# A change to a kernel

A Trainium2 kernel in raw Bass. Each change is traced through the code before it is run; then its result is given, and at the end why.

## The inputs

From the reference program:

~~~python
kernel_name = 'mk_decoder_postln_d2_seqx_r8_881eb0'
~~~

The reference program's inputs, by name, type and shape:

~~~text
x: float32 [4, 512, 128]
ctx_1024: float32 [4, 77, 128]
L0_attn_w_q: float32 [16, 128, 64]
L0_attn_w_k: float32 [16, 128, 64]
L0_attn_w_v: float32 [16, 128, 64]
L0_attn_w_o: float32 [1024, 128]
L0_xattn_wq: float32 [128, 128]
L0_xattn_bq: float32 [128]
L0_xattn_wk: float32 [128, 128]
L0_xattn_bk: float32 [128]
L0_xattn_wv: float32 [128, 128]
L0_xattn_bv: float32 [128]
L0_xattn_wo: float32 [128, 128]
L0_xattn_bo: float32 [128]
L0_ffn_auxfree_bias: float32 [8]
L0_ffn_router_w: float32 [8, 128]
L0_ffn_w1: float32 [8, 128, 128]
L0_ffn_w2: float32 [8, 128, 128]
L1_attn_W_q: float32 [128, 128]
L1_attn_b_q: float32 [128]
L1_attn_W_k: float32 [128, 128]
L1_attn_b_k: float32 [128]
L1_attn_W_v: float32 [128, 128]
L1_attn_b_v: float32 [128]
L1_attn_W_o: float32 [128, 128]
L1_attn_b_o: float32 [128]
L1_xattn_Wq: float32 [128, 1024]
L1_xattn_Wkv: float32 [128, 2048]
L1_xattn_Wo: float32 [1024, 128]
L1_xattn_ln1_w: float32 [128]
L1_xattn_ln1_b: float32 [128]
L1_xattn_ln2_w: float32 [128]
L1_xattn_ln2_b: float32 [128]
L1_ffn_up: float32 [8, 256, 128]
L1_ffn_gate: float32 [8, 256, 128]
L1_ffn_down: float32 [8, 128, 256]
L1_ffn_router: float32 [8, 128]
L1_ffn_w_up_s: float32 [256, 128]
L1_ffn_w_gate_s: float32 [256, 128]
L1_ffn_w_down_s: float32 [128, 256]
~~~

## The kernel

This version passes the check below. Parts that the changes do not touch are left out, as marked.

~~~python
from contextlib import ExitStack
import concourse.bass as bass
from concourse import mybir
F32 = mybir.dt.float32
F32R = mybir.dt.float32r
U32 = mybir.dt.uint32
ALU = mybir.AluOpType
ACT = mybir.ActivationFunctionType
AX = mybir.AxisListType.X
P = 128
BATCH = 4
T = 512
TT = T // P
CTX = 77
HEADS = 16
DH = 64
INNER = HEADS * DH
NC = INNER // P
DB = P // HEADS
EXP = 8
HID = 256
KEYS = T + CTX
KPAD = 592
KPIECE = KPAD // 2
TILES = HEADS * TT
CPAD = CTX + 1
EPS = 1e-5
TH = T // HEADS
QK_IN = 16 * 4 * 5
def build(nc, a):
    with ExitStack() as ctx:
        def sb(name, shape, dt=F32):
            return ctx.enter_context(nc.sbuf_tensor(name, shape, dt))
        def sem(name):
            return ctx.enter_context(nc.semaphore(name))
        signals = []
        def sig(name):
            signals.append(sem(name))
            return signals[-1]
        def sigs(tag, names):
            return {n: sig(f"{n}_{tag}") for n in names.split()}
        ps = ctx.enter_context(nc.psum_tensor("ps", [P, 8, 512], F32))
        pair = [ps[:, 2 * i:2 * i + 2, :].rearrange("p b c -> p (b c)") for i in range(3)]
        OB, YB = ps[:, 6, :], ps[:, 7, :]
# ... lines 45 to 47 left out
        G = {n: (sb(f"g{n}_h", [P, HEADS, P], F32R), sb(f"g{n}_l", [P, HEADS, P], F32R)) for n in "AE"}
# ... lines 49 to 55 left out
        rows_w = {n: sb(n, [P, w]) for n, w in (("bvB", P), ("boB", P), ("boD", P), ("biasC", EXP))}
        x_in, c_in, cz, cT = sb("x_in", [P, TT, P]), sb("c_in", [P, P]), sb("cz", [P, P]), sb("cT", [P, CTX])
        x0, x1, res = sb("x0", [P, TT, P]), sb("x1", [P, TT, P]), sb("res", [P, TT, P])
        keyh, keyl, key32 = sb("keyh", [P, KPAD], F32R), sb("keyl", [P, KPAD], F32R), sb("key32", [P, KPAD])
        xh, xl = keyh[:, 0:T], keyl[:, 0:T]
        stats, mv, veps, rstd = sb("stats", [P, TT, 6]), sb("mv", [P, TT, 2]), sb("veps", [P, TT]), sb("rstd", [P, TT])
        negm, sums, rec, diag = (sb(n, [P, TILES]) for n in ("negm", "sums", "rec", "diag"))
        lg, biased, top, idxf, oh1, oh2, tmp, comb = (sb(n, [P, TT, EXP]) for n in
                                                      ("lg", "biased", "top", "idxf", "oh1", "oh2", "tmp", "comb"))
        idx = sb("idx", [P, TT, 8], U32)
        gl, gm, gs, gr = sb("gl", [P, TT, 2]), sb("gm", [P, TT]), sb("gs", [P, TT]), sb("gr", [P, TT])
        AW, RW = 13056, 8192
        arena, arena_r = sb("arena", [P, AW]), sb("arena_r", [P, RW], F32R)
        def parts(base, *widths):
            at, out = 0, []
            for w in widths:
                out.append(base[:, at:at + w])
                at += w
            assert at <= base.shape[1], at
            return out
        raw = parts(arena, *[h.shape[1] for h, _ in split_w.values()], *[HEADS * P] * 4)
        raw_qk = [r.rearrange("p (h d) -> p h d", h=HEADS) for r in raw[len(split_w):]]
        V, *rest = parts(arena, 5 * INNER, *[T] * (NC - 1), *[KEYS] * 3, *[5 * P] * 4)
        V = V.rearrange("p (k n) -> p k n", k=5)
        ZT = rest[0:NC - 1] + [res[:].rearrange("p t d -> p (t d)")]
        pr, ptf = rest[NC - 1:NC + 2] + [key32[:, 0:KEYS]], rest[NC + 2:]
        pt = [v.rearrange("p (k q) -> p k q", k=5) for v in ptf]
        xT_in = arena[:, 5 * INNER:5 * INNER + T]
        ys = parts(arena_r, *[T] * 8)
        y_h, y_l = ys[0:4], ys[4:8]
        _, kb_h, kb_l = parts(arena_r, 8 * T, HEADS * CPAD, HEADS * CPAD)
        qb_h, qb_l = ys[0:2]
        kb = [v.rearrange("p (h j) -> p h j", h=HEADS) for v in (kb_h, kb_l)]
        k32, khB, klB = parts(x0[:].rearrange("p t d -> p (t d)"), CTX, CTX, CTX)
        v_b = x1[0:CTX].rearrange("p t d -> p (t d)")[:, 0:HEADS * (DB + 1)].rearrange("p (h d) -> p h d", h=HEADS)
        q32, aoB, aoT, xb, *pb = parts(arena, *[T] * 4, *[8 * CTX] * 4, *[8 * P] * 2)
        pb, pbtf = pb[0:4], pb[4:6]
        pb = [v.rearrange("p (h j) -> p h j", h=8) for v in pb]
        pbt = [v.rearrange("p (h q) -> p h q", h=8) for v in pbtf]
        h0, h1, silu0, silu1 = parts(arena, 2 * T, 2 * T, T, T)
        ht = [v.rearrange("p (c t) -> p c t", c=2) for v in (h0, h1)]
        silu = [silu0, silu1]
        QW = HEADS * P
        qk_parts = parts(arena_r, QW, QW, QW, QW)
        qs = [v.rearrange("p (c t) -> p c t", c=HEADS) for v in qk_parts[0:2]]
        ks = [v.rearrange("p (e c t) -> p e c t", e=4, c=HEADS) for v in qk_parts[2:4]]
        ex0, ex1, dg, qd, kd, vT, ovT, rr, *qk_hl = parts(arena, 4 * 640, 4 * 640, 4 * P, T, T, T, T, 4 * T, T, T, T, T)
        ex, dg, rr = [ex0, ex1], dg.rearrange("p (i q) -> p i q", i=4), rr.rearrange("p (i t) -> p i t", i=4)
        qk_scratch = nc.dram_tensor("qk_scratch", [4, P, T], F32, kind="Internal").ap()
        w_in, w_hi, w_lo = sem("weights_in"), sem("weights_hi"), sem("weights_lo")
        g_mm, g_hi, g_lo, const_ok = sem("g_product"), sem("g_hi"), sem("g_lo"), sem("constants_set")
        loaded, stored = sig("batch_loaded"), sig("out_stored")
        vstep = sig("vector_step")
        var_ok, rstd_ok, xn_ok = sig("variance_ready"), sig("rstd_ready"), sig("x_ready")
        xt_mm, xh_ok, xl_ok = sig("xT_product"), sig("xT_hi"), sig("xT_lo")
        key_ok = sig("keys_scaled")
        att = {n: sigs(n, "v_mm v_act v_dve y_mm y_hi y_lo score negmax prob norm tr pt pv z proj")
               for n in "AE"}
        B_ = sigs("B", "kv ksplit kb v q_mm q score sub prob tr pt pv ao aot_mm aot resid proj")
        C_ = sigs("C", "route gin gexp up act down acc")
        D_ = sigs("D", "zero qkv split scratch qk0 qk1 qk2 qk3 score negmax prob mask dsum r spread ov proj")
        F_ = sigs("F", "route up silu h down acc")
        loads = [(ident[:], a["ident"]), (tok_eye[:], a["tok_eye"]), (spread[:], a["spread"]),
                 (head_mask[:], a["head_mask"]), (expert_no[:], a["expert_no"])]
        loads += [(raw_qk[i][0:DH], a[n]) for i, n in enumerate(("wqA", "wkA", "wqE", "wkE"))]
        loads += [(raw[i], a[n]) for i, n in enumerate(split_w)]
        loads += [(t[:], a[n]) for n, t in plain_w.items()]
        loads += [(bqB[:], a["bqB"]), (bkB[:], a["bkB"]), (bD[:], a["bD"]), (lnE[:], a["lnE"])]
        loads += [(t[:], a[n].partition_broadcast(P)) for n, t in rows_w.items()]
        W_ALL = 16 * len(loads)
        def head_and_rows(i):
            return 2 * (i // (2 * TT)) + i % 2, i % (2 * TT) // 2
        setup = ctx.enter_context(ExitStack())
        block = setup.enter_context(nc.Block())
        @block.sync
        def _(sp):
            for dst, src in loads:
                sp.dma_start(dst, src).then_inc(w_in, 16)
        @block.gpsimd
        def _(pool):
            nc.gpsimd.memset(neg_half[:], -0.5).then_inc(const_ok, 1)
        @block.tensor
        def _(pe):
            pe.wait_ge(w_in, W_ALL)
            for i, n in enumerate("AE"):
                for h in range(HEADS):
                    pe.matmul(ps[:, 4 * i + h // 4, P * (h % 4):P * (h % 4) + P], raw_qk[2 * i][0:DH, h], raw_qk[2 * i + 1][0:DH, h],
                              start=True, stop=True).then_inc(g_mm, 1)
        @block.scalar
        def _(act):
            act.wait_ge(w_in, W_ALL)
            for (h, _), r in zip(split_w.values(), raw):
                nc.scalar.copy(h[:], r).then_inc(w_hi, 1)
            for i, n in enumerate("AE"):
                act.wait_ge(g_mm, HEADS * (i + 1))
                nc.scalar.mul(G[n][0][:].rearrange("p (b h) d -> p b (h d)", b=4), ps[:, 4 * i:4 * i + 4, :], DH ** -0.5
                              ).then_inc(g_hi, 1)
        @block.vector
        def _(dve):
            dve.wait_ge(w_in, W_ALL)
            nc.vector.memset(key32[:, KEYS:KPAD], 0.0).then_inc(const_ok, 1)
            for i, ((h, l), r) in enumerate(zip(split_w.values(), raw)):
                dve.wait_ge(w_hi, i + 1)
                nc.vector.tensor_tensor(l[:], r, h[:].bitcast(F32), ALU.subtract).then_inc(w_lo, 1)
            for i, n in enumerate("AE"):
                dve.wait_ge(g_hi, i + 1)
                for c in range(4):
                    g = [x[:, 4 * c:4 * c + 4, :].rearrange("p h d -> p (h d)") for x in G[n]]
                    ins = nc.vector.scalar_tensor_tensor(out=g[1], in0=ps[:, 4 * i + c, :], scalar=DH ** -0.5, in1=g[0].bitcast(F32),
                                                 op0=ALU.mult, op1=ALU.subtract)
                ins.then_inc(g_lo, 1)
            dve.wait_ge(g_lo, 2)
            nc.vector.memset(ps[:, 5, 0:P], 0.0).then_inc(const_ok, 1)
        setup.close()
        b = ctx.enter_context(nc.Fori(0, BATCH))
        body = ctx.enter_context(ExitStack())
        block = body.enter_context(nc.Block(no_gpsimd_drain=True))
        @block.sync
        def _(sp):
            one = bass.ds(b, 1)
            sp.dma_start(xT_in, a["xT"][one].rearrange("o p t -> (o p) t")).then_inc(loaded, 16)
            sp.dma_start(x_in[:], a["x"][one].rearrange("o p t d -> (o p) t d")).then_inc(loaded, 16)
            sp.dma_start(c_in[0:CTX], a["ctx"][one].rearrange("o p d -> (o p) d")).then_inc(loaded, 16)
            sp.dma_start(cT[:], a["cT"][one].rearrange("o p t -> (o p) t")).then_inc(loaded, 16)
            sp.wait_ge(D_["split"], 1)
            for i in range(4):
                sp.dma_start(qk_scratch[i], qk_hl[i]).then_inc(D_["scratch"], 16)
            sp.wait_ge(D_["zero"], 1)
            sp.wait_ge(D_["scratch"], 64)
            for u in range(4):
                if u >= 2:
                    sp.wait_ge(D_["score"], 4 * (u - 1))
                for row, (iq, ik) in enumerate(((0, 2), (1, 2), (0, 3), (1, 3))):
                    at = slice(DB * row, DB * row + DB)
                    src = qk_scratch[iq, :, u * P:(u + 1) * P].rearrange("(c x) t -> x c t", x=DB)
                    sp.dma_start(qs[u % 2][at].bitcast(F32), src).then_inc(D_[f"qk{u}"], 16)
                    for e in range(4):
                        src = qk_scratch[ik, :, u * P + TH * e:u * P + TH * e + TH].rearrange("(c x) t -> x c t", x=DB)
                        sp.dma_start(ks[u % 2][at, e].bitcast(F32), src).then_inc(D_[f"qk{u}"], 16)
            sp.wait_ge(xn_ok, 8)
            sp.dma_start(a["out"][one].rearrange("o p t d -> (o p) t d"), x1[:]).then_inc(stored, 16)
            sp.wait_ge(stored, 16)
        @block.gpsimd
        def _(pool):
            def inverse_root(b, k, rows=P, n=TT):
                pool.wait_ge(var_ok, k + 1)
                nc.gpsimd.tensor_tensor(rstd[0:rows, 0:n], veps[0:rows, 0:n], neg_half[0:rows, 0:n], ALU.pow).then_inc(rstd_ok, 1)
            pool.wait_ge(B_["ksplit"], 1)
            for x, src in zip(kb, (khB, klB)):
                ins = nc.gpsimd.tensor_tensor(x[:, :, 0:CTX], src[:, None, :].to_broadcast([P, HEADS, CTX]),
                                              head_mask[:][:, :, None].to_broadcast([P, HEADS, CTX]), ALU.mult)
            ins.then_inc(B_["kb"], 1)
            inverse_root(b, 0)
            pool.wait_ge(xn_ok, 1)
            nc.gpsimd.tensor_tensor(xb.rearrange("p (t d) -> p t d", t=TT), x0[:], rows_w["boB"][:][:, None, :].to_broadcast([P, TT, P]),
                                    ALU.add).then_inc(B_["resid"], 1)
            inverse_root(b, 1)
            pool.wait_ge(xn_ok, 2)
            nc.gpsimd.memset(arena_r[:].bitcast(F32), 0.0).then_inc(D_["zero"], 1)
            inverse_root(b, 2)
            for e in range(HEADS):
                pool.wait_ge(D_["prob"], 4 * e + 4)
                if e >= 1:
                    pool.wait_ge(D_["dsum"], e)
                v = ex[e % 2].rearrange("p (i k) -> p i k", k=640)[:, :, 0:P]
                nc.gpsimd.tensor_tensor(dg, v, ident[:, None, :].to_broadcast([P, 4, P]), ALU.mult).then_inc(D_["mask"], 1)
            inverse_root(b, 3)
            inverse_root(b, 4)
            inverse_root(b, 5, CTX, 1)
            inverse_root(b, 6)
            inverse_root(b, 7)
        @block.tensor
        def _(pe):
            def mm(out, lhsT, rhs, start=True, stop=True):
                return pe.matmul(out, lhsT, rhs, start=start, stop=stop, skip_group_check=True)
            def mm3(out, lhsT, rhs):
# ... lines 232 to 234 left out
                return mm(out, ll, rh, start=False)
            def cols(pieces, at):
                return [p[:, at] for p in pieces]
            XT = (xh, xl)
            tok = [slice(P * t, P * t + P) for t in range(TT)]
            def transpose_x(b, k, src, j):
                pe.wait_ge(xn_ok, k + 1)
                for t in range(TT):
                    ins = pe.transpose(YB[:, tok[t]], src[:, t], ident[:])
                ins.then_inc(xt_mm, 1)
            def attention(b, s, n, wv, nk, wo, kx):
                pe.wait_ge(xl_ok, kx)
                wv = split_w[wv]
                key = [slice(P * k, P * k + P) for k in range(TT)] + [slice(T, KEYS)]
                rows = [P] * TT + [CTX]
                for g in range(2 * nk):
# ... lines 251 to 253 left out
                    mm3(ps[0:rows[k], g % 4, :], cols((keyh, keyl), key[k]),
                                     cols(wv, slice(512 * half, 512 * half + 512))).then_inc(s["v_mm"], 1)
                def mix_head(h):
                    if h >= 1:
                        pe.wait_ge(s["y_lo"], h)
                    mm3(YB, [g[:, h, :] for g in G[n]], XT).then_inc(s["y_mm"], 1)
# ... lines 260 to 315 left out
            def project(b, s, ready, srcT, w, out):
                pe.wait_ge(ready, 1)
                for t in range(TT):
                    ins = mm(out[:, tok[t]], srcT[:, tok[t]], w[:])
                ins.then_inc(s["proj"], 1)
            def small_heads_kv(b):
                pe.wait_ge(loaded, 64)
                mm(ps[:, 4, 0:CTX], plain_w["wkB"][:], cT[:])
                mm(ps[0:CTX, 5, 0:P], cT[:], plain_w["wvB"][:]).then_inc(B_["kv"], 1)
            def small_heads(b):
                s = B_
                pe.wait_ge(xl_ok, 2)
                mm3(ps[:, 7, :], cols(split_w["wqB"], slice(0, P)), XT).then_inc(s["q_mm"], 1)
                pe.wait_ge(s["kb"], 1)
                pe.wait_ge(s["v"], 1)
                pe.wait_ge(s["q"], 1)
                for n in range(2 * TT + 3):
                    if n < 2 * TT:
                        i, half = divmod(n, 2)
                        if n >= 2:
                            pe.wait_ge(s["sub"], n - 1)
                        for g in (2 * half, 2 * half + 1):
                            at = slice(4 * CPAD * g, 4 * CPAD * (g + 1))
                            ins = mm3(ps[:, g, 0:4 * CPAD], (qb_h[:, tok[i]], qb_l[:, tok[i]]), (kb_h[:, at], kb_l[:, at]))
                        ins.then_inc(s["score"], 1)
                    m = n - 2
                    if 0 <= m < 2 * TT:
                        pe.wait_ge(s["prob"], m + 1)
                        for g in range(2):
                            if m >= 1:
                                pe.wait_ge(s["pt"], 2 * m + g - 1)
                            for h in range(4):
                                ins = pe.transpose(ps[0:CTX, 4 + g, P * h:P * h + P], pb[m % 4][:, 4 * g + h, :], ident[:])
                            ins.then_inc(s["tr"], 1)
                    m = n - 3
                    if m >= 0:
                        q, half = divmod(m, 2)
                        pe.wait_ge(s["pt"], 2 * m + 2)
                        if half == 0 and q >= 2:
                            pe.wait_ge(s["ao"], q - 1)
                        for h in range(8):
                            at = (DB + 1) * (8 * half + h)
                            ins = mm(ps[:, 6 + q % 2, at:at + DB + 1], pbt[m % 2][0:CTX, h, :], v_b[:, 8 * half + h, :])
                        ins.then_inc(s["pv"], 1)
                for t in range(TT):
                    pe.wait_ge(s["ao"], t + 1)
                    ins = pe.transpose(ps[:, 0, tok[t]], aoB[:, tok[t]], ident[:])
                ins.then_inc(s["aot_mm"], 1)
                project(b, s, s["aot"], aoT, plain_w["woB"], OB)
            def route(b, s, w, kx):
                pe.wait_ge(xl_ok, kx)
                for t in range(TT):
                    ins = mm3(YB[:, EXP * t:EXP * t + EXP], (xh[:, tok[t]], xl[:, tok[t]]), cols(split_w[w], slice(0, EXP)))
                ins.then_inc(s["route"], 1)
            def gelu_experts(b):
                s = C_
                route(b, s, "rC", 3)
                for e in range(EXP + 1):
                    if e < EXP:
                        if e >= 2:
                            pe.wait_ge(s["act"], e - 1)
                        mm3(ps[:, e % 2, :], cols(split_w["w1C"], slice(P * e, P * e + P)), XT).then_inc(s["up"], 1)
                    if e >= 1:
                        d = e - 1
                        pe.wait_ge(s["act"], e)
                        if d >= 2:
                            pe.wait_ge(s["acc"], d - 1)
                        for t in range(TT):
                            ins = mm(ps[:, 2 + d % 2, tok[t]], ht[d % 2][:, 0, tok[t]], plain_w["w2C"][:, d, :])
                        ins.then_inc(s["down"], 1)
            def diagonal_attention(b):
                s = D_
                pe.wait_ge(xl_ok, 4)
                for i in range(3):
                    mm3(ps[:, i, :], cols(split_w["wD"], slice(P * i, P * i + P)), XT).then_inc(s["qkv"], 1)
                for e in range(HEADS):
                    u = e // 4
                    if e % 4 == 0:
                        pe.wait_ge(s[f"qk{u}"], QK_IN)
                    if e >= 2:
                        pe.wait_ge(s["prob"], 4 * (e - 1))
                    for i in range(4):
                        ins = mm(ps[:, 4 * (e % 2) + i, :], ks[u % 2][:, e % 4, 4 * i:4 * i + 4, :].rearrange("p c t -> p (c t)"),
                                 qs[u % 2][:, :, TH * (e % 4):TH * (e % 4) + TH])
                    ins.then_inc(s["score"], 1)
                pe.wait_ge(s["r"], 1)
                for i in range(4):
                    ins = mm(ps[:, 0, :], spread[:, i, :], rr[:, i, :], start=i == 0, stop=i == 3)
                ins.then_inc(s["spread"], 1)
                project(b, s, s["ov"], ovT, plain_w["woD"], ps[:, 1, :])
            def swiglu_experts(b):
                s = F_
                route(b, s, "rF", 6)
                for j in range(2 * EXP + 4):
                    if j < 2 * EXP + 2:
                        e, c = divmod(j, 2)
                        if j >= 2:
                            pe.wait_ge(s["h"], j - 1)
                        mm(ps[:, 2 * (j % 2), :], plain_w["gateF"][:, e, P * c:P * c + P], key32[:, 0:T])
                        mm(ps[:, 2 * (j % 2) + 1, :], plain_w["upF"][:, e, P * c:P * c + P], key32[:, 0:T]).then_inc(s["up"], 1)
                    if j >= 3 and j % 2 == 1:
                        d = (j - 3) // 2
                        pe.wait_ge(s["h"], 2 * d + 2)
                        if d >= 2:
                            pe.wait_ge(s["acc"], d - 1)
                        for t in range(TT):
                            for c in range(2):
                                ins = mm(ps[:, 4 + d % 2, tok[t]], ht[d % 2][:, c, tok[t]], plain_w["downF"][:, d, c, :],
                                         start=c == 0, stop=c == 1)
                        ins.then_inc(s["down"], 1)
# ... lines 426 to 433 left out
            transpose_x(b, 4, x0, 3)
            pe.wait_ge(xn_ok, 6)
            pe.transpose(OB[:, 0:CTX], cz[0:CTX, :], ident[0:CTX, 0:CTX]).then_inc(xt_mm, 1)
            attention(b, att["E"], "E", "wvE", TT + 1, "woE", 5)
            transpose_x(b, 6, x0, 5)
            swiglu_experts(b)
        @block.scalar
        def _(act):
            def x_hi(b, j, src=None):
                if src is None:
                    act.wait_ge(xt_mm, j)
                    nc.scalar.copy(xh, YB).then_inc(xh_ok, 1)
                else:
                    nc.scalar.copy(keyh[:, 0:src.shape[1]], src).then_inc(xh_ok, 1)
            def attention(b, s, nk):
                rows = [P] * TT + [CTX]
                width = T if nk == TT else KEYS
                at = 0 if nk == TT else 512 - KPIECE
                for g in range(0, 2 * nk, 2):
                    k = g // 2
                    act.wait_ge(s["v_mm"], g + 1)
                    nc.scalar.copy(V[0:rows[k], k, 0:512], ps[0:rows[k], g % 4, :]).then_inc(s["v_act"], 1)
                def mix_hi(h):
                    act.wait_ge(s["y_mm"], h + 1)
                    nc.scalar.copy(y_h[h % 4], YB).then_inc(s["y_hi"], 1)
                mix_hi(0)
                mix_hi(1)
                for i in range(TILES + 3):
                    if i < TILES:
                        act.wait_ge(s["negmax"], i + 1)
                        if i >= 4:
                            act.wait_ge(s["tr"], i - 3)
                        nc.scalar.activation(pr[i % 4][:, 0:width], pair[i % 2][:, at:at + width], ACT.Exp,
                                             bias=negm[:, i:i + 1], accum_out=sums[:, i:i + 1]).then_inc(s["prob"], 1)
                    j = i - 3
                    if j >= 0:
                        act.wait_ge(s["tr"], j + 1)
                        if j >= 4:
                            act.wait_ge(s["pv"], (j - 4) // 2 + 1)
                        src = ps[:, 4 + j % 2, :] if nk == TT else pair[2][:, 0:P * nk]
                        nc.scalar.copy(ptf[j % 4][:, 0:P * nk], src).then_inc(s["pt"], 1)
                    h = i // (2 * TT) * 2 + 2
                    if i % (2 * TT) in (0, 3) and h < HEADS:
                        mix_hi(h if i % (2 * TT) == 0 else h + 1)
            act.wait_ge(loaded, 64)
            x_hi(b, 0, xT_in)
            attention(b, att["A"], TT)
            x_hi(b, 1)
            s = B_
            for n in range(2 * TT + 2):
                if n < 2 * TT:
                    act.wait_ge(s["sub"], n + 1)
                    nc.scalar.activation(pb[n % 4], pb[n % 4], ACT.Exp).then_inc(s["prob"], 1)
                m = n - 2
                if m >= 0:
                    if m >= 2:
                        act.wait_ge(s["pv"], m - 1)
                    for g in range(2):
                        act.wait_ge(s["tr"], 2 * m + g + 1)
                        nc.scalar.copy(pbtf[m % 2][0:CTX, 4 * P * g:4 * P * g + 4 * P], ps[0:CTX, 4 + g, :]).then_inc(s["pt"], 1)
            act.wait_ge(s["aot_mm"], 1)
            nc.scalar.copy(aoT, ps[:, 0, :]).then_inc(s["aot"], 1)
            x_hi(b, 2)
            s = C_
            act.wait_ge(s["gin"], 1)
            nc.scalar.activation(gl[:], gl[:], ACT.Exp).then_inc(s["gexp"], 1)
            for e in range(EXP):
                act.wait_ge(s["up"], e + 1)
                if e >= 2:
                    act.wait_ge(s["down"], e - 1)
                nc.scalar.activation(ht[e % 2][:, 0, :], ps[:, e % 2, :], ACT.Gelu).then_inc(s["act"], 1)
            x_hi(b, 3)
            s = D_
            for e in range(HEADS):
                act.wait_ge(s["negmax"], e + 1)
                if e >= 2:
                    act.wait_ge(s["mask"], e - 1)
                for i in range(4):
                    c = 4 * e + i
                    nc.scalar.activation(ex[e % 2][:, T * i:T * i + T], ps[:, 4 * (e % 2) + i, :], ACT.Exp,
                                                      bias=negm[:, c:c + 1], accum_out=sums[:, c:c + 1]).then_inc(s["prob"], 1)
            act.wait_ge(key_ok, 1)
            x_hi(b, 4, key32[:])
            attention(b, att["E"], TT + 1)
            x_hi(b, 6)
            s = F_
            for j in range(2 * EXP + 2):
                act.wait_ge(s["up"], j + 1)
                if j >= 2:
                    act.wait_ge(s["h"], j - 1)
                nc.scalar.activation(silu[j % 2], ps[:, 2 * (j % 2), :], ACT.Silu).then_inc(s["silu"], 1)
        @block.vector
        def _(dve):
            v = nc.vector
            steps = [0]
            def link(ins):
                steps[0] += 1
                ins.then_inc(vstep, 1)
                dve.wait_ge(vstep, steps[0])
            def over(t, shape, axis):
                at = [slice(None)] * t.ndim
                at.insert(axis, None)
                return t[tuple(at)].to_broadcast(shape)
            def norm(b, k, src, dst, rows=P, n=TT):
                for t in range(n):
                    ins = v.bn_stats(stats[0:rows, t, :], src[0:rows, t, :])
                link(ins)
                for t in range(n):
                    ins = v.bn_aggr(mv[0:rows, t, :], stats[0:rows, t, :])
                link(ins)
                v.tensor_scalar(veps[0:rows, 0:n], mv[0:rows, 0:n, 1], EPS, None, ALU.add).then_inc(var_ok, 1)
                dve.wait_ge(rstd_ok, k + 1)
                for t in range(n):
                    ins = v.tensor_scalar(dst[0:rows, t, :], src[0:rows, t, :], mv[0:rows, t, 0:1], rstd[0:rows, t:t + 1],
                                          ALU.subtract, ALU.mult)
                return ins.then_inc(xn_ok, 1)
            def x_lo(b, j, src=None, width=T, keep=False):
                dve.wait_ge(xh_ok, j)
                if keep:
                    v.tensor_copy(key32[:, 0:T], YB)
                v.tensor_tensor(keyl[:, 0:width], YB if src is None else src, keyh[:, 0:width].bitcast(F32),
                                         ALU.subtract).then_inc(xl_ok, 1)
            def attention(b, s, nk):
                rows = [P] * TT + [CTX]
                width = T if nk == TT else KEYS
                at = 0 if nk == TT else 512 - KPIECE
                for g in range(1, 2 * nk, 2):
                    k = g // 2
                    dve.wait_ge(s["v_mm"], g + 1)
                    v.tensor_copy(V[0:rows[k], k, 512:1024], ps[0:rows[k], g % 4, :]).then_inc(s["v_dve"], 1)
                def mix_lo(h):
                    dve.wait_ge(s["y_hi"], h + 1)
                    v.tensor_tensor(y_l[h % 4], YB, y_h[h % 4].bitcast(F32), ALU.subtract).then_inc(s["y_lo"], 1)
                mix_lo(0)
                mix_lo(1)
                for i in range(TILES + 6):
                    if i < TILES:
                        dve.wait_ge(s["score"], i + 1)
                        v.tensor_reduce(negm[:, i:i + 1], pair[i % 2][:, at:at + width], AX, ALU.max,
                                        negate=True).then_inc(s["negmax"], 1)
                    if i >= 2 * TT + 5 and i % (2 * TT) == 5:
                        c = i // (2 * TT) - 1
                        dve.wait_ge(s["pv"], TT * (c + 1))
                        v.tensor_copy(ZT[c], OB).then_inc(s["z"], 1)
                    if 1 <= i <= TILES:
                        j = i - 1
                        dve.wait_ge(s["prob"], j + 1)
                        link(v.reciprocal(rec[:, j:j + 1], sums[:, j:j + 1]))
                        v.tensor_scalar(pr[j % 4][:, 0:width], pr[j % 4][:, 0:width], rec[:, j:j + 1], None, ALU.mult
                                        ).then_inc(s["norm"], 1)
                        h = i // (2 * TT) * 2 + 2
                        if i % (2 * TT) in (1, 4) and h < HEADS:
                            mix_lo(h if i % (2 * TT) == 1 else h + 1)
                dve.wait_ge(s["proj"], 1)
            tiles = lambda t: t.rearrange("p (t d) -> p t d", t=TT)
            def small_heads_kv(b):
                s = B_
                dve.wait_ge(s["kv"], 1)
                for x in kb:
                    v.memset(x.bitcast(F32)[:, :, CTX:CPAD], 0.0)
                v.memset(v_b[:, :, DB:DB + 1], 1.0)
                link(v.tensor_scalar(k32, ps[:, 4, 0:CTX], bkB[:, 0:1], None, ALU.add))
                link(v.tensor_copy(khB.bitcast(F32R), k32))
                v.tensor_tensor(klB.bitcast(F32R), k32, khB, ALU.subtract).then_inc(s["ksplit"], 1)
                v.tensor_tensor(v_b[:, :, 0:DB], ps[0:CTX, 5, 0:P].rearrange("p (h d) -> p h d", h=HEADS),
                                rows_w["bvB"][0:CTX].rearrange("p (h d) -> p h d", h=HEADS), ALU.add).then_inc(s["v"], 1)
            def small_heads(b):
                s = B_
                dve.wait_ge(s["q_mm"], 1)
                link(v.tensor_scalar(q32, YB, bqB[:, 0:1], DB ** -0.5, ALU.add, ALU.mult))
                link(v.tensor_copy(qb_h, q32))
                v.tensor_tensor(qb_l, q32, qb_h.bitcast(F32), ALU.subtract).then_inc(s["q"], 1)
                for n in range(2 * TT + 4):
                    if n < 2 * TT:
                        half = n % 2
                        S = ps[:, 2 * half:2 * half + 2, 0:4 * CPAD].rearrange("p b (h j) -> p b h j", h=4)[:, :, :, 0:CTX]
                        m = negm[:, 8 * n:8 * n + 8].rearrange("p (b h) -> p b h", b=2)
                        dve.wait_ge(s["score"], n + 1)
                        link(v.tensor_reduce(m, S, AX, ALU.max))
                        if n >= 4:
                            dve.wait_ge(s["tr"], 2 * (n - 4) + 2)
                        v.tensor_tensor(pb[n % 4].rearrange("p (b h) j -> p b h j", b=2), S,
                                        over(m, [P, 2, 4, CTX], 3), ALU.subtract).then_inc(s["sub"], 1)
                    if n >= 5 and n % 2 == 1:
                        q = (n - 5) // 2
                        c = slice(HEADS * q, HEADS * q + HEADS)
                        dve.wait_ge(s["pv"], 2 * q + 2)
                        o = ps[:, 6 + q % 2, 0:HEADS * (DB + 1)].rearrange("p (h d) -> p h d", h=HEADS)
                        link(v.reciprocal(rec[:, c], o[:, :, DB]))
                        v.tensor_tensor(aoB[:, P * q:P * q + P].rearrange("p (h d) -> p h d", h=HEADS), o[:, :, 0:DB],
                                        over(rec[:, c], [P, HEADS, DB], 2), ALU.mult).then_inc(s["ao"], 1)
                dve.wait_ge(s["proj"], 1)
            def pick(b, scores):
# ... lines 627 to 632 left out
                link(v.tensor_copy(idxf[:], idx[:]))
            def one_hot(dst, n):
                return v.tensor_tensor(dst[:], over(expert_no[:], [P, TT, EXP], 1),
                                       idxf[:, :, n:n + 1].to_broadcast([P, TT, EXP]), ALU.is_equal)
            def accumulate(b, s, e, x, bank, weighted=True):
                dve.wait_ge(s["down"], e + 1)
                if e >= 1:
                    dve.wait_ge(s["acc"], e)
                for t in range(TT):
                    base = (x if e == 0 else res)[:, t, :]
                    o = ps[:, bank, P * t:P * t + P]
                    if weighted:
                        ins = v.scalar_tensor_tensor(out=res[:, t, :], in0=o, scalar=comb[:, t, e:e + 1], in1=base,
                                                     op0=ALU.mult, op1=ALU.add)
                    else:
                        ins = v.tensor_tensor(res[:, t, :], o, base, ALU.add)
                ins.then_inc(s["acc"], 1)
            def gelu_experts(b):
                s = C_
                dve.wait_ge(s["route"], 1)
                logits = YB[:, 0:TT * EXP].rearrange("p (t e) -> p t e", t=TT)
                v.tensor_copy(lg[:], logits)
                link(v.tensor_tensor(biased[:], logits, over(rows_w["biasC"][:], [P, TT, EXP], 1), ALU.add))
                pick(b, biased)
                one_hot(oh1, 0)
                link(one_hot(oh2, 1))
                for n, oh in enumerate((oh1, oh2)):
                    link(v.tensor_tensor(tmp[:], lg[:], oh[:], ALU.mult))
                    link(v.tensor_reduce(gl[:, :, n:n + 1], tmp[:], AX, ALU.add))
                link(v.tensor_reduce(gm[:], gl[:], AX, ALU.max))
                v.tensor_tensor(gl[:], gl[:], over(gm[:], [P, TT, 2], 2), ALU.subtract).then_inc(s["gin"], 1)
                dve.wait_ge(s["gexp"], 1)
                link(v.tensor_reduce(gs[:], gl[:], AX, ALU.add))
                link(v.reciprocal(gr[:], gs[:]))
                link(v.tensor_tensor(gl[:], gl[:], over(gr[:], [P, TT, 2], 2), ALU.mult))
                v.tensor_tensor(comb[:], oh1[:], gl[:, :, 0:1].to_broadcast([P, TT, EXP]), ALU.mult)
                link(v.tensor_tensor(tmp[:], oh2[:], gl[:, :, 1:2].to_broadcast([P, TT, EXP]), ALU.mult))
                link(v.tensor_tensor(comb[:], comb[:], tmp[:], ALU.add))
                for e in range(EXP):
                    accumulate(b, s, e, x1, 2 + e % 2)
                dve.wait_ge(s["acc"], EXP)
            def diagonal_attention(b):
# ... lines 675 to 683 left out
                for e in range(HEADS + 1):
                    if e < HEADS:
                        dve.wait_ge(s["score"], e + 1)
                        v.tensor_reduce(negm[:, 4 * e:4 * e + 4], ps[:, 4 * (e % 2):4 * (e % 2) + 4, :], AX,
                                                       ALU.max, negate=True).then_inc(s["negmax"], 1)
                    if e >= 1:
                        dve.wait_ge(s["mask"], e)
# ... lines 691 to 702 left out
            def swiglu_experts(b):
                s = F_
                dve.wait_ge(s["route"], 1)
                link(v.tensor_copy(lg[:], YB[:, 0:TT * EXP].rearrange("p (t e) -> p t e", t=TT)))
                pick(b, lg)
                link(one_hot(comb, 0))
                for j in range(2 * EXP + 2):
                    e, c = divmod(j, 2)
                    dve.wait_ge(s["silu"], j + 1)
                    if e >= 2 and c == 0:
                        dve.wait_ge(s["down"], e - 1)
                    v.tensor_tensor(ht[e % 2][:, c, :], ps[:, 2 * (j % 2) + 1, :], silu[j % 2], ALU.mult).then_inc(s["h"], 1)
                    if c == 1 and e >= 1:
                        accumulate(b, s, e - 1, x0, 4 + (e - 1) % 2)
                accumulate(b, s, EXP, x0, 4 + EXP % 2, weighted=False)
                dve.wait_ge(s["acc"], EXP + 1)
            dve.wait_ge(loaded, 64)
            x_lo(b, 1, xT_in)
            small_heads_kv(b)
            attention(b, att["A"], TT)
            link(v.scalar_tensor_tensor(out=res[:], in0=x_in[:], scalar=2.0, in1=tiles(YB), op0=ALU.mult, op1=ALU.add))
            norm(b, 0, res, x0)
            x_lo(b, 2)
            small_heads(b)
            dve.wait_ge(B_["resid"], 1)
            link(v.tensor_tensor(res[:], tiles(OB), tiles(xb), ALU.add))
            norm(b, 1, res, x1)
            x_lo(b, 3)
            gelu_experts(b)
            norm(b, 2, res, x0)
            x_lo(b, 4)
            diagonal_attention(b)
            link(v.tensor_tensor(res[:], tiles(ps[:, 1, :]), over(rows_w["boD"][:], [P, TT, P], 1), ALU.add))
            link(v.tensor_tensor(res[:], res[:], x0[:], ALU.add))
            norm(b, 3, res, x1)
            dve.wait_ge(xn_ok, 4)
            norm(b, 4, x1, x0)
            dve.wait_ge(xn_ok, 5)
            norm(b, 5, c_in[:].rearrange("p (o d) -> p o d", o=1), cz[:].rearrange("p (o d) -> p o d", o=1), CTX, 1)
            dve.wait_ge(xt_mm, 4)
            v.tensor_scalar(key32[:, 0:T], YB, lnE[:, 2:3], lnE[:, 3:4], ALU.mult, ALU.add)
            dve.wait_ge(xt_mm, 5)
            v.tensor_scalar(key32[:, T:KEYS], OB[:, 0:CTX], lnE[:, 0:1], lnE[:, 1:2], ALU.mult, ALU.add).then_inc(key_ok, 1)
            x_lo(b, 5, key32[:], KPAD)
            attention(b, att["E"], TT + 1)
            link(v.tensor_tensor(res[:], tiles(YB), x1[:], ALU.add))
            norm(b, 6, res, x0)
            x_lo(b, 6, keep=True)
            swiglu_experts(b)
            norm(b, 7, res, x1)
        body.close()
        numbers = [s.num for s in signals]
        assert numbers == list(range(numbers[0], numbers[0] + len(numbers)))
        nc.sync.sem_clear(range(numbers[0], numbers[-1] + 1))
        nc.all_engine_barrier()
def kernel(**inputs):
    import numpy as np
    import concourse.bacc as bacc
    from concourse.bass_utils import run_bass_kernel_spmd
    x = {k: np.ascontiguousarray(v) for k, v in inputs.items()}
    f32 = np.float32
    cat = np.concatenate
    def by_head(w):
        return w.transpose(2, 1, 0)
    def out_proj(w):
        return w.reshape(NC, P, P).transpose(1, 0, 2)
    wkv = x["L1_xattn_Wkv"]
    part, col = np.arange(P), np.arange(P)
    spread = np.zeros((P, 4, P), f32)
    for i in range(4):
        spread[:, i, :] = col[None, :] // DB == 4 * i + part[:, None] // TH
    arrays = {
        "xT": x["x"].transpose(0, 2, 1), "x": x["x"].reshape(BATCH, TT, P, P).transpose(0, 2, 1, 3),
        "ctx": x["ctx_1024"], "cT": x["ctx_1024"].transpose(0, 2, 1),
        "ident": np.eye(P, dtype=f32), "spread": spread,
        "tok_eye": (part[:, None] % TH == np.arange(TH)[None, :]).astype(f32),
        "head_mask": (part[:, None] // DB == np.arange(HEADS)[None, :]).astype(f32),
        "expert_no": np.tile(np.arange(EXP, dtype=f32), (P, 1)),
        "wqA": by_head(x["L0_attn_w_q"].transpose(1, 0, 2)), "wkA": by_head(x["L0_attn_w_k"].transpose(1, 0, 2)),
        "wqE": by_head(x["L1_xattn_Wq"].reshape(P, HEADS, DH)), "wkE": by_head(wkv[:, :INNER].reshape(P, HEADS, DH)),
        "wvA": x["L0_attn_w_v"].transpose(1, 0, 2).reshape(P, INNER), "wvE": wkv[:, INNER:],
        "woA": out_proj(x["L0_attn_w_o"]), "woE": out_proj(x["L1_xattn_Wo"]),
        "wqB": x["L0_xattn_wq"], "wkB": x["L0_xattn_wk"], "wvB": x["L0_xattn_wv"], "woB": x["L0_xattn_wo"],
        "bqB": x["L0_xattn_bq"].reshape(P, 1), "bkB": x["L0_xattn_bk"].reshape(P, 1),
        "bvB": x["L0_xattn_bv"], "boB": x["L0_xattn_bo"], "boD": x["L1_attn_b_o"], "biasC": x["L0_ffn_auxfree_bias"],
        "w1C": x["L0_ffn_w1"].transpose(2, 0, 1).reshape(P, EXP * P), "w2C": x["L0_ffn_w2"].transpose(2, 0, 1),
        "rC": x["L0_ffn_router_w"].T, "rF": x["L1_ffn_router"].T,
        "wD": cat([x["L1_attn_W_q"], x["L1_attn_W_k"], x["L1_attn_W_v"]], axis=1), "woD": x["L1_attn_W_o"],
        "bD": np.stack([x["L1_attn_b_q"], x["L1_attn_b_k"], x["L1_attn_b_v"]], axis=1),
        "lnE": np.stack([x["L1_xattn_ln1_w"], x["L1_xattn_ln1_b"], x["L1_xattn_ln2_w"], x["L1_xattn_ln2_b"]], axis=1),
        "gateF": cat([x["L1_ffn_gate"], x["L1_ffn_w_gate_s"][None]]).transpose(2, 0, 1),
        "upF": cat([x["L1_ffn_up"], x["L1_ffn_w_up_s"][None]]).transpose(2, 0, 1),
        "downF": cat([x["L1_ffn_down"], x["L1_ffn_w_down_s"][None]]).transpose(2, 0, 1).reshape(2, P, EXP + 1, P)
                 .transpose(1, 2, 0, 3),
    }
    arrays = {k: np.ascontiguousarray(v) for k, v in arrays.items()}
    nc = bacc.Bacc("TRN2", target_bir_lowering=False, num_devices=1)
    aps = {k: nc.dram_tensor(k + "_dram", v.shape, mybir.dt.from_np(v.dtype), kind="ExternalInput").ap()
           for k, v in arrays.items()}
    aps["out"] = nc.dram_tensor("out_dram", (BATCH, P, TT, P), F32, kind="ExternalOutput").ap()
    build(nc, aps)
    r = run_bass_kernel_spmd(nc, [{k + "_dram": v for k, v in arrays.items()}], core_ids=[0])
    out = r.results[0]["out_dram"]
    return np.ascontiguousarray(out.transpose(0, 2, 1, 3).reshape(BATCH, T, P))
~~~

## The check

Each version is built for the chip and then run in the instruction-level simulator with its race detector on. The run must end, and the outputs must be finite and agree with the reference within bounds. A version can fail by a data race, a semaphore race, a deadlock, NaN or inf, wrong values, a read of memory that it has not written, or a refusal by the build. The simulator fills memory that was never written with NaN and refuses most reads of bytes that still belong to an earlier tile.

## Change 1, to the kernel above

~~~diff
--- before.py
+++ after.py
@@ -26,7 +26,6 @@
 CPAD = CTX + 1
 EPS = 1e-5
 TH = T // HEADS
-QK_IN = 16 * 4 * 5
 def build(nc, a):
     with ExitStack() as ctx:
         def sb(name, shape, dt=F32):
@@ -64,7 +63,8 @@
                                                       ("lg", "biased", "top", "idxf", "oh1", "oh2", "tmp", "comb"))
         idx = sb("idx", [P, TT, 8], U32)
         gl, gm, gs, gr = sb("gl", [P, TT, 2]), sb("gm", [P, TT]), sb("gs", [P, TT]), sb("gr", [P, TT])
-        AW, RW = 13056, 8192
+        v_b = sb("v_b", [CTX, HEADS, DB + 1])
+        AW, RW = 13031, 8192
         arena, arena_r = sb("arena", [P, AW]), sb("arena_r", [P, RW], F32R)
         def parts(base, *widths):
             at, out = 0, []
@@ -87,7 +87,6 @@
         qb_h, qb_l = ys[0:2]
         kb = [v.rearrange("p (h j) -> p h j", h=HEADS) for v in (kb_h, kb_l)]
         k32, khB, klB = parts(x0[:].rearrange("p t d -> p (t d)"), CTX, CTX, CTX)
-        v_b = x1[0:CTX].rearrange("p t d -> p (t d)")[:, 0:HEADS * (DB + 1)].rearrange("p (h d) -> p h d", h=HEADS)
         q32, aoB, aoT, xb, *pb = parts(arena, *[T] * 4, *[8 * CTX] * 4, *[8 * P] * 2)
         pb, pbtf = pb[0:4], pb[4:6]
         pb = [v.rearrange("p (h j) -> p h j", h=8) for v in pb]
@@ -101,9 +100,11 @@
         ks = [v.rearrange("p (e c t) -> p e c t", e=4, c=HEADS) for v in qk_parts[2:4]]
         ex0, ex1, dg, qd, kd, vT, ovT, rr, *qk_hl = parts(arena, 4 * 640, 4 * 640, 4 * P, T, T, T, T, 4 * T, T, T, T, T)
         ex, dg, rr = [ex0, ex1], dg.rearrange("p (i q) -> p i q", i=4), rr.rearrange("p (i t) -> p i t", i=4)
-        qk_scratch = nc.dram_tensor("qk_scratch", [4, P, T], F32, kind="Internal").ap()
+        q_scratch = nc.dram_tensor("q_scratch", [4, DB, 4, HEADS, P], F32, kind="Internal").ap()
+        k_scratch = nc.dram_tensor("k_scratch", [4, DB, 4, 4, HEADS, TH], F32, kind="Internal").ap()
         w_in, w_hi, w_lo = sem("weights_in"), sem("weights_hi"), sem("weights_lo")
         g_mm, g_hi, g_lo, const_ok = sem("g_product"), sem("g_hi"), sem("g_lo"), sem("constants_set")
+        last_stored = sem("last_out_stored")
         loaded, stored = sig("batch_loaded"), sig("out_stored")
         vstep = sig("vector_step")
         var_ok, rstd_ok, xn_ok = sig("variance_ready"), sig("rstd_ready"), sig("x_ready")
@@ -122,6 +123,12 @@
         loads += [(t[:], a[n]) for n, t in plain_w.items()]
         loads += [(bqB[:], a["bqB"]), (bkB[:], a["bkB"]), (bD[:], a["bD"]), (lnE[:], a["lnE"])]
         loads += [(t[:], a[n].partition_broadcast(P)) for n, t in rows_w.items()]
+        def batch_inputs(one):
+            return [(xT_in, a["xT"][one].rearrange("o p t -> (o p) t")),
+                    (x_in[:], a["x"][one].rearrange("o p t d -> (o p) t d")),
+                    (c_in[0:CTX], a["ctx"][one].rearrange("o p d -> (o p) d")),
+                    (cT[:], a["cT"][one].rearrange("o p t -> (o p) t"))]
+        loads += batch_inputs(slice(BATCH - 1, BATCH))
         W_ALL = 16 * len(loads)
         def head_and_rows(i):
             return 2 * (i // (2 * TT)) + i % 2, i % (2 * TT) // 2
@@ -154,6 +161,7 @@
         def _(dve):
             dve.wait_ge(w_in, W_ALL)
             nc.vector.memset(key32[:, KEYS:KPAD], 0.0).then_inc(const_ok, 1)
+            nc.vector.memset(x1[:], 0.0).then_inc(const_ok, 1)
             for i, ((h, l), r) in enumerate(zip(split_w.values(), raw)):
                 dve.wait_ge(w_hi, i + 1)
                 nc.vector.tensor_tensor(l[:], r, h[:].bitcast(F32), ALU.subtract).then_inc(w_lo, 1)
@@ -167,33 +175,31 @@
             dve.wait_ge(g_lo, 2)
             nc.vector.memset(ps[:, 5, 0:P], 0.0).then_inc(const_ok, 1)
         setup.close()
-        b = ctx.enter_context(nc.Fori(0, BATCH))
+        loop = ctx.enter_context(ExitStack())
+        b = loop.enter_context(nc.Fori(0, BATCH))
         body = ctx.enter_context(ExitStack())
         block = body.enter_context(nc.Block(no_gpsimd_drain=True))
         @block.sync
         def _(sp):
             one = bass.ds(b, 1)
-            sp.dma_start(xT_in, a["xT"][one].rearrange("o p t -> (o p) t")).then_inc(loaded, 16)
-            sp.dma_start(x_in[:], a["x"][one].rearrange("o p t d -> (o p) t d")).then_inc(loaded, 16)
-            sp.dma_start(c_in[0:CTX], a["ctx"][one].rearrange("o p d -> (o p) d")).then_inc(loaded, 16)
-            sp.dma_start(cT[:], a["cT"][one].rearrange("o p t -> (o p) t")).then_inc(loaded, 16)
+            sp.dma_start(a["out"][one].rearrange("o p t d -> (o p) t d"), x1[:]).then_inc(stored, 16)
             sp.wait_ge(D_["split"], 1)
-            for i in range(4):
-                sp.dma_start(qk_scratch[i], qk_hl[i]).then_inc(D_["scratch"], 16)
+            for row, (iq, ik) in enumerate(((0, 2), (1, 2), (0, 3), (1, 3))):
+                sp.dma_start(q_scratch[row].rearrange("x u c t -> c x u t"), qk_hl[iq]).then_inc(D_["scratch"], 16)
+                sp.dma_start(k_scratch[row].rearrange("x u e c t -> c x (u e) t"), qk_hl[ik]).then_inc(D_["scratch"], 16)
             sp.wait_ge(D_["zero"], 1)
-            sp.wait_ge(D_["scratch"], 64)
+            sp.wait_ge(D_["scratch"], 16 * 8)
             for u in range(4):
                 if u >= 2:
                     sp.wait_ge(D_["score"], 4 * (u - 1))
-                for row, (iq, ik) in enumerate(((0, 2), (1, 2), (0, 3), (1, 3))):
-                    at = slice(DB * row, DB * row + DB)
-                    src = qk_scratch[iq, :, u * P:(u + 1) * P].rearrange("(c x) t -> x c t", x=DB)
-                    sp.dma_start(qs[u % 2][at].bitcast(F32), src).then_inc(D_[f"qk{u}"], 16)
-                    for e in range(4):
-                        src = qk_scratch[ik, :, u * P + TH * e:u * P + TH * e + TH].rearrange("(c x) t -> x c t", x=DB)
-                        sp.dma_start(ks[u % 2][at, e].bitcast(F32), src).then_inc(D_[f"qk{u}"], 16)
-            sp.wait_ge(xn_ok, 8)
-            sp.dma_start(a["out"][one].rearrange("o p t d -> (o p) t d"), x1[:]).then_inc(stored, 16)
+                sp.dma_start(qk_parts[u % 2][0:4 * DB].bitcast(F32), q_scratch[:, :, u].rearrange("r x c t -> (r x) (c t)")
+                             ).then_inc(D_[f"qk{u}"], 16)
+                sp.dma_start(qk_parts[2 + u % 2][0:4 * DB].bitcast(F32),
+                             k_scratch[:, :, u].rearrange("r x e c t -> (r x) (e c t)")).then_inc(D_[f"qk{u}"], 16)
+            sp.wait_ge(xn_ok, 7)
+            for dst, src in batch_inputs(one):
+                sp.dma_start(dst, src).then_inc(loaded, 16)
+            sp.wait_ge(loaded, 64)
             sp.wait_ge(stored, 16)
         @block.gpsimd
         def _(pool):
@@ -319,7 +325,6 @@
                     ins = mm(out[:, tok[t]], srcT[:, tok[t]], w[:])
                 ins.then_inc(s["proj"], 1)
             def small_heads_kv(b):
-                pe.wait_ge(loaded, 64)
                 mm(ps[:, 4, 0:CTX], plain_w["wkB"][:], cT[:])
                 mm(ps[0:CTX, 5, 0:P], cT[:], plain_w["wvB"][:]).then_inc(B_["kv"], 1)
             def small_heads(b):
@@ -391,7 +396,7 @@
                 for e in range(HEADS):
                     u = e // 4
                     if e % 4 == 0:
-                        pe.wait_ge(s[f"qk{u}"], QK_IN)
+                        pe.wait_ge(s[f"qk{u}"], 32)
                     if e >= 2:
                         pe.wait_ge(s["prob"], 4 * (e - 1))
                     for i in range(4):
@@ -475,8 +480,6 @@
                     h = i // (2 * TT) * 2 + 2
                     if i % (2 * TT) in (0, 3) and h < HEADS:
                         mix_hi(h if i % (2 * TT) == 0 else h + 1)
-            act.wait_ge(loaded, 64)
-            x_hi(b, 0, xT_in)
             attention(b, att["A"], TT)
             x_hi(b, 1)
             s = B_
@@ -543,6 +546,8 @@
                 link(ins)
                 v.tensor_scalar(veps[0:rows, 0:n], mv[0:rows, 0:n, 1], EPS, None, ALU.add).then_inc(var_ok, 1)
                 dve.wait_ge(rstd_ok, k + 1)
+                if k == 1:
+                    dve.wait_ge(stored, 16)
                 for t in range(n):
                     ins = v.tensor_scalar(dst[0:rows, t, :], src[0:rows, t, :], mv[0:rows, t, 0:1], rstd[0:rows, t:t + 1],
                                           ALU.subtract, ALU.mult)
@@ -716,21 +721,21 @@
                         accumulate(b, s, e - 1, x0, 4 + (e - 1) % 2)
                 accumulate(b, s, EXP, x0, 4 + EXP % 2, weighted=False)
                 dve.wait_ge(s["acc"], EXP + 1)
-            dve.wait_ge(loaded, 64)
-            x_lo(b, 1, xT_in)
+            link(v.tensor_copy(xh, xT_in))
+            v.tensor_tensor(xl, xT_in, xh.bitcast(F32), ALU.subtract).then_inc(xl_ok, 1)
             small_heads_kv(b)
             attention(b, att["A"], TT)
             link(v.scalar_tensor_tensor(out=res[:], in0=x_in[:], scalar=2.0, in1=tiles(YB), op0=ALU.mult, op1=ALU.add))
             norm(b, 0, res, x0)
-            x_lo(b, 2)
+            x_lo(b, 1)
             small_heads(b)
             dve.wait_ge(B_["resid"], 1)
             link(v.tensor_tensor(res[:], tiles(OB), tiles(xb), ALU.add))
             norm(b, 1, res, x1)
-            x_lo(b, 3)
+            x_lo(b, 2)
             gelu_experts(b)
             norm(b, 2, res, x0)
-            x_lo(b, 4)
+            x_lo(b, 3)
             diagonal_attention(b)
             link(v.tensor_tensor(res[:], tiles(ps[:, 1, :]), over(rows_w["boD"][:], [P, TT, P], 1), ALU.add))
             link(v.tensor_tensor(res[:], res[:], x0[:], ALU.add))
@@ -743,11 +748,11 @@
             v.tensor_scalar(key32[:, 0:T], YB, lnE[:, 2:3], lnE[:, 3:4], ALU.mult, ALU.add)
             dve.wait_ge(xt_mm, 5)
             v.tensor_scalar(key32[:, T:KEYS], OB[:, 0:CTX], lnE[:, 0:1], lnE[:, 1:2], ALU.mult, ALU.add).then_inc(key_ok, 1)
-            x_lo(b, 5, key32[:], KPAD)
+            x_lo(b, 4, key32[:], KPAD)
             attention(b, att["E"], TT + 1)
             link(v.tensor_tensor(res[:], tiles(YB), x1[:], ALU.add))
             norm(b, 6, res, x0)
-            x_lo(b, 6, keep=True)
+            x_lo(b, 5, keep=True)
             swiglu_experts(b)
             norm(b, 7, res, x1)
         body.close()
@@ -755,6 +760,9 @@
         assert numbers == list(range(numbers[0], numbers[0] + len(numbers)))
         nc.sync.sem_clear(range(numbers[0], numbers[-1] + 1))
         nc.all_engine_barrier()
+        loop.close()
+        nc.sync.dma_start(a["out"][0], x1[:]).then_inc(last_stored, 16)
+        nc.sync.wait_ge(last_stored, 16)
 def kernel(**inputs):
     import numpy as np
     import concourse.bacc as bacc
@@ -768,12 +776,13 @@
         return w.reshape(NC, P, P).transpose(1, 0, 2)
     wkv = x["L1_xattn_Wkv"]
     part, col = np.arange(P), np.arange(P)
+    after = [1, 2, 3, 0]
     spread = np.zeros((P, 4, P), f32)
     for i in range(4):
         spread[:, i, :] = col[None, :] // DB == 4 * i + part[:, None] // TH
     arrays = {
-        "xT": x["x"].transpose(0, 2, 1), "x": x["x"].reshape(BATCH, TT, P, P).transpose(0, 2, 1, 3),
-        "ctx": x["ctx_1024"], "cT": x["ctx_1024"].transpose(0, 2, 1),
+        "xT": x["x"].transpose(0, 2, 1)[after], "x": x["x"].reshape(BATCH, TT, P, P).transpose(0, 2, 1, 3)[after],
+        "ctx": x["ctx_1024"][after], "cT": x["ctx_1024"].transpose(0, 2, 1)[after],
         "ident": np.eye(P, dtype=f32), "spread": spread,
         "tok_eye": (part[:, None] % TH == np.arange(TH)[None, :]).astype(f32),
         "head_mask": (part[:, None] // DB == np.arange(HEADS)[None, :]).astype(f32),
@@ -802,5 +811,5 @@
     aps["out"] = nc.dram_tensor("out_dram", (BATCH, P, TT, P), F32, kind="ExternalOutput").ap()
     build(nc, aps)
     r = run_bass_kernel_spmd(nc, [{k + "_dram": v for k, v in arrays.items()}], core_ids=[0])
-    out = r.results[0]["out_dram"]
+    out = r.results[0]["out_dram"][after]
     return np.ascontiguousarray(out.transpose(0, 2, 1, 3).reshape(BATCH, T, P))
~~~

### Trace

1. The diff, hunk by hunk.
   - The constant `QK_IN` is removed.
   - `v_b` becomes its own SBUF tensor, [77, 16, 9]. `AW` goes from 13056 to 13031, and the old alias of `v_b` on `x1` goes.
   - `qk_scratch` becomes `q_scratch` and `k_scratch` in DRAM. A semaphore `last_stored` is added outside `signals`.
   - `batch_inputs` is added, and its four DMAs, with index 3, join the setup `loads`. They write `xT_in`, `x_in`, `c_in`, `cT`.
   - Setup gains a memset of `x1`.
   - The sync body stores `x1` first, writes the scratch with eight DMAs, reads it with two per `u`, and loads the next batch at its end.
   - PE loses `wait_ge(loaded, 64)`; its `qk` wait becomes 32.
   - ACT loses its `loaded` wait and `x_hi(b, 0, xT_in)`.
   - DVE gains a `stored` wait in `norm` k=1, makes `xh` and `xl` itself, and the `x_lo` indices drop by one.
   - After the loop comes a final store of `x1` to `out[0]`. Host arrays are permuted by `after`.

2. Arena size. The widest printed carve is V's: 5120 + 7*512 + 3*589 + 4*640 = 5120 + 3584 + 1767 + 2560 = 13031, exactly the new `AW`. The D carve is 2560*2 + 512 + 4*512 + 2048 + 4*512 = 11776. Both fit. Added SBUF per partition is 136 or 144 words for `v_b` less 25; 16*9 = 144, so 576 - 100 = 476 bytes. The full total cannot be formed because tensors are declared in left-out lines.

3. Batch rotation. `xT` index 3 after `[after]` is batch 0, so setup loads batch 0. Trip b=0 loads index 0, batch 1, for trip 1; trip 2 loads index 2, batch 3, for trip 3; trip 3 reloads batch 0, unused. Trip 0 stores zeros to `out[0]`, trip 1 stores batch 0 to `out[1]`, trip 3 stores batch 2 to `out[3]`, and the last store puts batch 3 in `out[0]`. `out[after]` gives batches 0, 1, 2, 3. The rotation is right.

4. Where do the new setup loads land? `xT_in = arena[:, 5 * INNER:5 * INNER + T]` is columns 5120 to 5631 on all 128 partitions. The same arena holds `raw = parts(arena, *[h.shape[1] for h, _ in split_w.values()], *[HEADS * P] * 4)`. Let S be the sum of the split widths. The four raw q/k pieces occupy S to S + 8191. The assert in `parts` forces S + 8192 <= 13031, so S <= 4839, below 5120, and S + 8192 is above 5632 for any S. Columns 5120 to 5631 therefore lie wholly inside the `raw_qk` pieces, whatever the hidden `split_w` says. With the widths that the host arrays suggest (1024*3 + 128 + 384 + 8 + 8 = 3600), they lie in `raw_qk[0]`, columns 3600 to 5647, which is `wqA`.

5. Are those two writes separated? The `wqA` family is loaded by `(raw_qk[i][0:DH], a[n])`, partitions 0 to 63, every column. `xT_in` covers partitions 0 to 127. Both are in `loads`, issued by `for dst, src in loads: sp.dma_start(dst, src).then_inc(w_in, 16)`, with no wait between them. The Trainium skill's DMA page states that two DMAs on the same engine or queue are not ordered in their writes, and only the completion semaphore orders them. The only wait is `wait_ge(w_in, W_ALL)` on the consumers, after all of them. So 64 partitions by 512 words have two unordered writers.

6. Does the overlap also harm the reader? PE reads `raw_qk[2 * i][0:DH, h]` after `W_ALL`, in setup. If `xT` lands last, part of `wqA` is batch-0 activations and the product G for A is wrong for about four heads. If it lands first, rows 0 to 63 of `xT_in` hold weights and trip 0 starts from a wrong input. Either order spoils a result, so even without the race report the run could not agree. In the old version `xT_in` was loaded inside the loop, after `setup.close()`, when `raw` was dead. The other three inputs, `x_in`, `c_in` and `cT`, are their own tensors and do not collide.

7. `x1`. The trip's store reads `x1`; the first later writer is `norm(b, 1, res, x1)`, which now has `if k == 1: dve.wait_ge(stored, 16)`. The old `v_b` alias, written earlier in the trip, is gone. The first trip's reader has the setup memset before it. Closed.

8. The loads at the trip's end. They wait on `xn_ok` 7. At that point `x_in` was last read before norm 0, `c_in` by norm 5 and `cT` by `small_heads_kv`. `swiglu_experts` uses arena columns 0 to 3071 only, clear of 5120. `wait_ge(loaded, 64)` on sync, before `sem_clear` and the all-engine barrier, covers the removed waits on PE, ACT and DVE.

9. Counts. `xh_ok` now receives five increments, from x_hi 1, 2, 3, 4 and 6; `x_lo` waits 1 to 5 in that order. `xl_ok` still reaches 6. `qk{u}` gets 2*16 = 32, matching PE. Scratch gets 8*16 = 128, matching `16 * 8`. Consistent.

10. Scratch layout. Destination `c x u t` is 16 by 8 by 4 by 128 = 65536 elements, and source [128, 512] is 65536 in the same order, p = 8c + x. The k form, 16 by 8 by 16 by 32, also has 65536. The two sides differ in rank; the Trainium skill does not say whether the builder takes that, so nothing is rested on it. Reads into partitions 0 to 31 merge `(r x)` with a uniform step, and the rest of the zeroed arena_r stays zero after `D_["zero"]`.

11. Weighing. Step 5 is certain on every schedule and occurs in setup, before the loop: two DMA writes to the same SBUF bytes with nothing ordering them. The race detector should meet it before any wrong output is compared. Wrong values are the consequence if the detector let it by; a refusal over the unequal DMA ranks of step 10 is the lesser possibility. The forecast is a data race.

Verdict before the run: it fails with a data race (chance of passing: 4 in 100).

### Result

The version failed with a data race.

~~~text
RaceCondition: Single-core race (core 0)
WRITE(arena) without proper synchronization with prior op WRITE(arena) that updates weights_in to 96, but this WRITE only waited on weights_in >= 0. Both are SDMA packets (numbered per (queue, engine) ring, over the whole run, in the order their producers registered them): prior is packets on HWDGE queue of SP (qSPDynamicHW) engines 0,1,2,3,4,5,6,7,8,9,10,11,12,13,14,15 (#5 on engine 0); current is packets on HWDGE queue of SP (qSPDynamicHW) engines 0,1,2,3,4,5,6,7,8,9,10,11,12,13,14,15 (#34 on engine 0): the two DMAs spray these bytes over their engines differently (or the simulator does not  [cut]
Prior Instruction I-57 :  SP DMACopy out=[dt.float32@arena_set+3600:[[13031, 64], [1, 2048]]] in=[dt.float32@wqA_dram_set:[[2048, 64], [1, 2048]]] queue=qSPDynamicHW mode=Copy oob_is_err=True cce_op=AluOpType.bypass single_packet=False ant_dge_precooked=False  update:S[weights_in]+=16
Current Instruction I-86 :  SP DMACopy out=[dt.float32@arena_set+5120:[[13031, 128], [1, 512]]] in=[dt.float32@xT_dram_set+196608:[[512, 128], [1, 512]]] queue=qSPDynamicHW mode=Copy oob_is_err=True cce_op=AluOpType.bypass single_packet=False ant_dge_precooked=True  update:S[weights_in]+=16
~~~

## Trying a fix

Step 5 found this fault. Prior I-57 is the `wqA` load, `arena` 3600 to 5647; current I-86 writes `xT_in` from 5120, having waited on `weights_in` >= 0. A repair must load `xT_in` after setup's products have read the raw weights, and finish before trip 0.

~~~diff
--- before.py
+++ after.py
@@ -106,4 +106,5 @@
         g_mm, g_hi, g_lo, const_ok = sem("g_product"), sem("g_hi"), sem("g_lo"), sem("constants_set")
         last_stored = sem("last_out_stored")
+        first_in = sem("first_xT_in")
         loaded, stored = sig("batch_loaded"), sig("out_stored")
         vstep = sig("vector_step")
@@ -129,5 +130,6 @@
                     (c_in[0:CTX], a["ctx"][one].rearrange("o p d -> (o p) d")),
                     (cT[:], a["cT"][one].rearrange("o p t -> (o p) t"))]
-        loads += batch_inputs(slice(BATCH - 1, BATCH))
+        first_xT, *first_rest = batch_inputs(slice(BATCH - 1, BATCH))
+        loads += first_rest
         W_ALL = 16 * len(loads)
         def head_and_rows(i):
@@ -139,4 +141,7 @@
             for dst, src in loads:
                 sp.dma_start(dst, src).then_inc(w_in, 16)
+            sp.wait_ge(g_mm, 2 * HEADS)
+            sp.dma_start(*first_xT).then_inc(first_in, 16)
+            sp.wait_ge(first_in, 16)
         @block.gpsimd
         def _(pool):
~~~

`g_mm` reaches 32 only after PE waited for `W_ALL` and ran every product, so the late load follows both the `wqA` write and its reads. `W_ALL` shrinks with `loads`, and the new semaphore stays outside `signals`. Sync waits for 16 before the setup block closes. Remaining risks are the scratch copies of unequal rank, the unseen lines, and the last `xn_ok` increment, ordered before `sem_clear` only by the block's end. A pass is likely. Chance of passing: 85 in 100.

The patched version passed the check.

The run confirms that the patched version ends without a race and with values in bounds, though it was not run on a chip. The patch cures the fault. It waits for 32 of setup's products where the 16 of A suffice. The sentence that a repair must load `xT_in` after the products is too strong: `xT_in` could also move within `arena` past `raw`, which ends at 11792.

## Why change 1 failed

The rule comes from the Trainium skill's page "DMA: Bandwidth & Descriptors" and from the message: DMAs on one queue are not ordered in their writes; only the completion semaphore orders them. Before the change, `xT_in` was loaded inside the loop, after `setup.close()`, when `raw` was dead. Ordering the two writes alone would not do, since `wqA` must stay until PE has read it. Either order loses one load, so a chip would be harmed.

The trace in hindsight. The forecast before the first run was right. Steps 4 and 5 decided it: they named the two writers, and the message confirms the place of `wqA`, which step 4 had taken from host array widths because the declaration of `split_w` is left out. Its bound on S did not need that guess.

Step 6 is inexact: "wrong for about four heads". Columns 5120 to 5631 are 1520 to 2031 within `wqA`, which touch five heads, 11 to 15, though the width is four heads' worth.

The doubt in step 10, over unequal DMA ranks, is settled for the build and simulator, since the patched version keeps those lines. No second fault showed.

To carry over. When a load is moved earlier, into a group of loads that carry no waits between them, compare its destination bytes, partitions and columns both, with every other destination in that group and with what the shared buffer must still hold then.
